# A change to a kernel

A Trainium2 kernel in Tile for eight cores. Each change is traced through the code before it is run; then its result is given, and at the end why.

## The inputs

From the reference program:

~~~python
kernel_name = 'mk_audio_tower_d1_tok_aud1d512_r4_2ed2b3'
~~~

The reference program's inputs, by name, type and shape, before any split over the cores:

~~~text
x: bfloat16 [64, 5000]
L0_tok_weight: bfloat16 [16, 5000, 128]
L0_tok_bias: bfloat16 [16, 128]
L0_tok_mask: bfloat16 [5000, 128]
L0_attn_W_dq: bfloat16 [128, 64]
L0_attn_W_uq: bfloat16 [64, 128]
L0_attn_W_qr: bfloat16 [64, 16]
L0_attn_W_dkv: bfloat16 [128, 85]
L0_attn_W_ukv: bfloat16 [85, 256]
L0_attn_W_kr: bfloat16 [128, 16]
L0_attn_W_o: bfloat16 [128, 128]
L0_attn_q_ln_g: bfloat16 [64]
L0_attn_q_ln_b: bfloat16 [64]
L0_attn_kv_ln_g: bfloat16 [85]
L0_attn_kv_ln_b: bfloat16 [85]
L0_ffn_gate_w: bfloat16 [64, 128]
L0_ffn_w1: bfloat16 [64, 128, 64]
L0_ffn_w3: bfloat16 [64, 128, 64]
L0_ffn_w2: bfloat16 [64, 64, 128]
L0_ffn_sw1: bfloat16 [128, 128]
L0_ffn_sw3: bfloat16 [128, 128]
L0_ffn_sw2: bfloat16 [128, 128]
~~~

## The kernel

This version passes the check below.

~~~python
import ml_dtypes
import numpy as np
from concourse import mybir, bass
A = ("core_a", "core_b", "hbm")
BF = mybir.dt.bfloat16
F32 = mybir.dt.float32
I32 = mybir.dt.int32
OP = mybir.AluOpType
ACT = mybir.ActivationFunctionType
AX = mybir.AxisListType
NEG = -1e30
SC = 1.0 / np.sqrt(18.0)
def input_shard_spec():
    return {
        "x": (None, A),
        "L0_tok_weight": (None, A, None),
        "L0_tok_mask": (A, None),
    }
def _tables():
    t = np.arange(128)
    pos = t % 16
    q = t[:, None] % 32
    k = np.arange(32)[None, :]
    allowed = (q // 16 == k // 16) & (k <= q)
    mb = np.where(allowed, 0.0, NEG).astype(np.float32)
    ut = (t[:, None] < t[None, :]).astype(np.float32)
    sel = np.zeros((128, 128), np.float32)
    for e in range(16):
        sel[e] = (pos == e)
    bt = np.concatenate([mb, mb, ut, sel], 1)
    qt = np.ones((128, 128), np.float32)
    for p in range(128):
        c = p % 32
        if c in (16, 17):
            qt[p] = np.cos(pos)
        elif c in (18, 19):
            qt[p] = np.sin(pos)
    ft = np.concatenate([qt, np.cos(pos)[:, None], np.sin(pos)[:, None]], 1)
    place = np.zeros((32, 384), np.float32)
    for h in range(8):
        for c in range(2):
            place[2 * h + c, 32 * h + 16 + c] = 1.0
            place[16 + 2 * h + c, 32 * h + 18 + c] = 1.0
    low = np.zeros((8, 8 * 128), np.float32)
    for r in range(8):
        low[:r, r * 128:(r + 1) * 128] = 1.0
    b = ml_dtypes.bfloat16
    return bt.astype(b), ft.astype(np.float32), place.astype(b), low.astype(b)
def kernel(tc, ins, outs):
    nc = tc.nc
    out = outs[0]
    W = ins["L0_tok_weight"]
    bt_np, ft_np, place_np, low_np = _tables()
    bt_d = nc.inline_tensor(bt_np)
    ft_d = nc.inline_tensor(ft_np)
    place_d = nc.inline_tensor(place_np)
    low_d = nc.inline_tensor(low_np)
    pid = nc.sync.partition_id()
    ET = mybir.EngineType
    CH = [2, 2, 2, 2, 2, 2, 2, 1, 1]
    with tc.sbuf_pool(name="sb", bufs=1) as sb, \
         tc.psum_pool(name="psh", bufs=1) as psh, \
         tc.psum_pool(name="psm", bufs=2) as psm, \
         tc.manual_schedule(engines={ET.PE, ET.Activation, ET.DVE, ET.SP}):
        def T(shape, dt, name):
            return sb.tile(shape, dt, name=name)
        def misc(dt=F32):
            t = psm.tile([128, 512], F32, name="m")
            return t[:] if dt == F32 else t[:].bitcast(BF)
        dummy = psh.tile([128, 512], F32, name="dummy")
        h_ps = psh.tile([128, 512], F32, name="h")
        h = h_ps[:, 0:128]
        zt = T([128, 128], BF, "zt")
        nc.vector.memset(zt[:], 0.0)
        def warm(n, cols=128):
            r = zt[:] if cols == 128 else zt[:].unsqueeze(1).broadcast_to([128, cols // 128, 128])
            for _ in range(n):
                nc.tensor.matmul(dummy[:, 0:cols], lhsT=zt[:], rhs=r, start=True, stop=True, skip_group_check=True)
        ident = T([128, 128], BF, "ident")
        nc.gpsimd.memset(ident[:], 1.0)
        nc.gpsimd.affine_select(ident[:], ident[:], pattern=[[-1, 128]], compare_op=OP.is_equal,
                                fill=0.0, base=0, channel_multiplier=1)
        ident = ident[:]
        xs = T([64, 625], BF, "xs")
        mk = T([125, 640], BF, "mk")
        nc.sync.dma_start(out=xs[:], in_=ins["x"][:, :])
        nc.scalar.dma_start(out=mk[:], in_=ins["L0_tok_mask"].rearrange("(p j) d -> p (j d)", p=125))
        nc.scalar.preload_act_table_set("natural_log_exp_and_others")
        wt = []
        e0 = 0
        for c, n in enumerate(CH):
            w = T([125, n, 640], BF, "w%d" % c)
            nc.sync.dma_start(out=w[:], in_=W[e0:e0 + n].rearrange("e (p j) d -> p e (j d)", p=125))
            wt.append(w)
            e0 += n
        wraw = T([128, 213], BF, "wraw")
        kr = T([128, 16], BF, "kr")
        ukv = T([85, 256], BF, "ukv")
        uq = T([64, 128], BF, "uq")
        qr = T([64, 16], BF, "qr")
        wo = T([128, 128], BF, "wo")
        gw = T([64, 128], BF, "gw")
        bias = T([16, 128], BF, "bias")
        gbq = T([64, 2], BF, "gbq")
        gbk = T([117, 2], BF, "gbk")
        sw1 = T([128, 128], BF, "sw1")
        sw3 = T([128, 128], BF, "sw3")
        sw2 = T([128, 128], BF, "sw2")
        bt = T([128, 320], BF, "bt")
        ft = T([128, 130], F32, "ft")
        wkr = T([117, 384], BF, "wkr")
        low = T([8, 128], BF, "low")
        nc.gpsimd.memset(gbk[:, 0:1], 1.0)
        nc.gpsimd.memset(gbk[:, 1:2], 0.0)
        pq = nc.gpsimd
        pq.dma_start(out=gbq[:, 0:1], in_=ins["L0_attn_q_ln_g"].rearrange("(p o) -> p o", o=1))
        pq.dma_start(out=gbq[:, 1:2], in_=ins["L0_attn_q_ln_b"].rearrange("(p o) -> p o", o=1))
        pq.dma_start(out=gbk[0:85, 0:1], in_=ins["L0_attn_kv_ln_g"].rearrange("(p o) -> p o", o=1))
        pq.dma_start(out=gbk[0:85, 1:2], in_=ins["L0_attn_kv_ln_b"].rearrange("(p o) -> p o", o=1))
        pq.dma_start(out=kr[:], in_=ins["L0_attn_W_kr"][:, :])
        pq.dma_start(out=qr[:], in_=ins["L0_attn_W_qr"][:, :])
        pq.dma_start(out=bias[:], in_=ins["L0_tok_bias"][:, :])
        pq.dma_start(out=wkr[85:117, :], in_=place_d[:, :])
        dq = nc.sync
        dq.dma_start(out=wraw[:, 0:64], in_=ins["L0_attn_W_dq"][:, :])
        dq.dma_start(out=wraw[:, 64:149], in_=ins["L0_attn_W_dkv"][:, :])
        dq.dma_start(out=ukv[:], in_=ins["L0_attn_W_ukv"][:, :])
        dq.dma_start(out=uq[:], in_=ins["L0_attn_W_uq"][:, :])
        dq.dma_start(out=bt[:], in_=bt_d[:, :])
        dq.dma_start(out=ft[:], in_=ft_d[:, :])
        dq.dma_start(out=wo[:], in_=ins["L0_attn_W_o"][:, :])
        dq.dma_start(out=gw[:], in_=ins["L0_ffn_gate_w"][:, :])
        mb2 = bt[:, 0:64]
        ut = bt[:, 64:192]
        sel = bt[0:16, 192:320]
        qtab = ft[:, 0:128]
        shift = T([128, 128], BF, "shift")
        nc.gpsimd.memset(shift[:], 1.0)
        nc.gpsimd.affine_select(shift[:], shift[:], pattern=[[-1, 128]], compare_op=OP.is_equal,
                                fill=0.0, base=1, channel_multiplier=1)
        zq = T([128, 65], BF, "zq")
        zk = T([128, 118], BF, "zk")
        vv = T([128, 8, 17], BF, "vv")
        G = T([128, 128], BF, "G")
        ones = T([128, 1], BF, "ones")
        eps = T([128, 1], F32, "eps")
        wqr = T([64, 8, 32], BF, "wqr")
        nc.gpsimd.memset(zq[:, 0:1], 1.0)
        nc.gpsimd.memset(zk[:, 0:1], 1.0)
        nc.gpsimd.memset(vv[:, :, 16:17], 1.0)
        nc.gpsimd.memset(G[:], 0.0)
        nc.gpsimd.memset(ones[:], 1.0)
        nc.gpsimd.memset(eps[:], 1e-5)
        nc.gpsimd.memset(wqr[:], 0.0)
        nc.gpsimd.memset(wkr[0:85, :], 0.0)
        cent = T([128, 128], BF, "cent")
        nc.vector.tensor_scalar(cent[:], ident, -1.0 / 128, None, op0=OP.add)
        warm(4, 512)
        xT = T([125, 5, 64], BF, "xT")
        xtp = misc(BF)
        for j in range(5):
            nc.tensor.transpose(xtp[0:125, 64 * j:64 * j + 64], xs[:, j:j + 621:5], ident[0:64, 0:64])
        nc.vector.tensor_copy(xT[:].rearrange("p a b -> p (a b)"), xtp[0:125, 0:320])
        warm(5, 512)
        mine = T([64, 16, 128], BF, "mine")
        aq = T([64, 65], BF, "aq")
        ak = T([117, 118], BF, "ak")
        gbf = T([117, 4], F32, "gbf")
        esel = T([128, 64, 32], BF, "esel")
        krp = kr[:].rearrange("p (h c) -> p h c", c=2)
        def pairs(lo):
            return wraw[:, lo:lo + 16].rearrange("p (h c) -> p h c", c=2)
        e0 = 0
        with tc.psum_pool(name="psw", bufs=4) as psw:
            for c, n in enumerate(CH):
                nc.vector.tensor_tensor(wt[c][:], wt[c][:], mk[:].unsqueeze(1).broadcast_to([125, n, 640]), op=OP.mult)
                acc = psw.tile([64, 512], F32, name="acc")
                for j in range(5):
                    nc.tensor.matmul(acc[:, 0:128 * n], lhsT=xT[:, j, :], rhs=wt[c][:, :, 128 * j:128 * j + 128],
                                     start=(j == 0), stop=(j == 4))
                nc.scalar.copy(mine[:, e0:e0 + n, :].rearrange("p a b -> p (a b)"), acc[:, 0:128 * n])
                e0 += n
                if c == 1:
                    nc.scalar.copy(esel[:, 0:32, :], ident[:, 0:32].unsqueeze(2).broadcast_to([128, 32, 32]))
                if c == 2:
                    nc.scalar.copy(esel[:, 32:64, :], ident[:, 32:64].unsqueeze(2).broadcast_to([128, 32, 32]))
                if c == 5:
                    nc.vector.tensor_copy(gbf[0:64, 0:2], gbq[:])
                    nc.vector.tensor_copy(gbf[:, 2:4], gbk[:])
                    nc.vector.tensor_scalar(aq[:], shift[0:64, 0:65], gbf[0:64, 0:1], None, op0=OP.mult)
                    nc.vector.tensor_copy(aq[:, 0:1], gbq[:, 1:2])
                    nc.vector.tensor_scalar(ak[:], shift[0:117, 0:118], gbf[:, 2:3], None, op0=OP.mult)
                    nc.vector.tensor_copy(ak[:, 0:1], gbk[:, 1:2])
                if c == 6:
                    nc.vector.tensor_copy(wraw[:, 149:165], kr[:])
                    nc.vector.tensor_copy(pairs(165)[:, :, 0:1], krp[:, :, 1:2])
                    nc.vector.tensor_scalar(pairs(165)[:, :, 1:2], krp[:, :, 0:1], -1.0, None, op0=OP.mult)
                    nc.vector.tensor_scalar(wraw[:, 181:197], wraw[:, 165:181], -1.0, None, op0=OP.mult)
                    nc.vector.tensor_copy(wraw[:, 197:213], kr[:])
        every = T([128, 8, 128], BF, "every")
        with tc.collective(replica_groups=[list(range(8))], shared_outs=[every[:]], sems=1) as cc:
            (recv,) = cc.sems
            inc = cc.remote_dma_broadcast_einops(every[:], mine[:].rearrange("p e d -> p (e d)"), remote_sem=recv,
                                                 rearrange="R (S b) (e p) -> S (b e) R p", sizes={"e": 16})
            cc.wait_inc(recv, inc, acquire=[every[:]])
        w1 = [T([128, 16, 64], BF, "w1_%d" % i) for i in range(4)]
        w3 = [T([128, 16, 64], BF, "w3_%d" % i) for i in range(4)]
        w2 = [T([128, 4, 256], BF, "w2_%d" % i) for i in range(4)]
        nc.gpsimd.tensor_copy(w1[0][0:1, 0, 0:1], mine[0:1, 15, 0:1])
        for i in range(4):
            nc.sync.dma_start(out=w1[i][:], in_=ins["L0_ffn_w1"][16 * i:16 * i + 16].rearrange("e d h -> d e h"))
            nc.sync.dma_start(out=w3[i][:], in_=ins["L0_ffn_w3"][16 * i:16 * i + 16].rearrange("e d h -> d e h"))
            nc.sync.dma_start(out=w2[i][:], in_=ins["L0_ffn_w2"][16 * i:16 * i + 16].rearrange(
                "e (h j) d -> (e h) (j d)", j=2).rearrange("(g p) f -> p g f", p=128))
            if i == 0:
                nc.sync.dma_start(out=sw1[:], in_=ins["L0_ffn_sw1"][:, :])
                nc.sync.dma_start(out=sw3[:], in_=ins["L0_ffn_sw3"][:, :])
                nc.sync.dma_start(out=sw2[:], in_=ins["L0_ffn_sw2"][:, :])
                nc.sync.dma_start(out=low[:], in_=low_d[:, bass.ds(pid * 128, 128)])
        nc.gpsimd.tensor_copy(wqr[:, :, 0:16], uq[:].rearrange("p (h c) -> p h c", c=16))
        qr3 = qr[:].rearrange("p (h c) -> p h c", c=2)
        nc.gpsimd.tensor_copy(wqr[:, :, 16:18], qr3)
        nc.gpsimd.tensor_copy(wqr[:, :, 18:20], qr3)
        nc.gpsimd.tensor_copy(wkr[0:85, 0:256].rearrange("p (h c) -> p h c", c=32)[:, :, 0:16],
                              ukv[:, 0:128].rearrange("p (h c) -> p h c", c=16))
        nc.gpsimd.tensor_copy(wkr[0:85, 256:384], ukv[:, 128:256])
        wpp = misc()
        nc.tensor.matmul(wpp[:, 0:213], lhsT=cent[:], rhs=wraw[:], start=True, stop=True)
        wp = T([128, 213], BF, "wp")
        rs = T([128, 2], F32, "rs")
        nc.vector.reduce_sum(rs[:, 0:1], wpp[:, 0:64], axis=AX.X)
        nc.vector.reduce_sum(rs[:, 1:2], wpp[:, 64:149], axis=AX.X)
        nc.vector.tensor_scalar(rs[:, 0:1], rs[:, 0:1], 1.0 / 64, None, op0=OP.mult)
        nc.vector.tensor_scalar(rs[:, 1:2], rs[:, 1:2], 1.0 / 85, None, op0=OP.mult)
        nc.scalar.copy(wp[:, 149:213], wpp[:, 149:213])
        nc.vector.tensor_scalar(wp[:, 0:64], wpp[:, 0:64], rs[:, 0:1], None, op0=OP.subtract)
        nc.vector.tensor_scalar(wp[:, 64:149], wpp[:, 64:149], rs[:, 1:2], None, op0=OP.subtract)
        wqp = misc()
        nc.tensor.matmul(wqp[0:65, 0:256], lhsT=aq[:], rhs=wqr[:].rearrange("p h c -> p (h c)"), start=True, stop=True)
        wq = T([65, 256], BF, "wq")
        nc.scalar.activation(wq[:], wqp[0:65, 0:256], ACT.Copy, scale=float(SC))
        wkp = misc()
        nc.tensor.matmul(wkp[0:118, 0:384], lhsT=ak[:], rhs=wkr[:], start=True, stop=True)
        wk = T([118, 384], BF, "wk")
        nc.scalar.copy(wk[:], wkp[0:118, 0:384])
        warm(8)
        htp = misc()
        nc.tensor.matmul(htp[:, 0:128], lhsT=bias[:], rhs=sel, start=True, stop=False)
        for r in range(8):
            nc.tensor.matmul(htp[:, 0:128], lhsT=every[:, r, :], rhs=ident, start=False, stop=(r == 7))
        hT = T([128, 128], BF, "hT")
        nc.vector.tensor_copy(hT[:], htp[:, 0:128])
        nc.tensor.matmul(h, lhsT=sel, rhs=bias[:], start=True, stop=False, skip_group_check=True)
        def hsum(a, b):
            for r in range(a, b):
                nc.tensor.matmul(h, lhsT=ident, rhs=every[:, r, :], start=False, stop=False, skip_group_check=True)
        hsum(0, 5)
        up = misc()
        nc.tensor.matmul(up[:, 0:213], lhsT=hT[:], rhs=wp[:], start=True, stop=True)
        hsum(5, 8)
        warm(6)
        st = T([128, 3, 6], F32, "st")
        mv = T([128, 3, 2], F32, "mv")
        nc.vector.bn_stats(st[:, 0, :], up[:, 0:64])
        nc.vector.bn_stats(st[:, 1, :], up[:, 64:149])
        nc.vector.bn_stats(st[:, 2, :], h)
        nc.vector.bn_aggr(mv[:, 2, :], st[:, 2, :])
        e1 = T([128, 1], F32, "e1")
        vr = T([128, 3], F32, "vr")
        rr = T([128, 3], F32, "rr")
        nc.vector.bn_aggr(mv[:, 0, :], st[:, 0, :])
        nc.vector.bn_aggr(mv[:, 1, :], st[:, 1, :])
        nc.vector.tensor_scalar(vr[:, 2:3], mv[:, 2, 1:2], 1e-5, None, op0=OP.add)
        nc.vector.tensor_scalar(e1[:], mv[:, 2, 1:2], 1e-5, 1e-5, op0=OP.add, op1=OP.mult)
        nc.vector.tensor_scalar(vr[:, 0:2], mv[:, 0:2, 1], e1[:, 0:1], None, op0=OP.add)
        nc.scalar.activation(rr[:], vr[:], ACT.Ln)
        nc.scalar.activation(rr[:], rr[:], ACT.Exp, scale=-0.5)
        t1 = T([128, 32], F32, "t1")
        xr = T([128, 32], F32, "xr")
        nc.vector.tensor_scalar(t1[:], up[:, 149:181], ft[:, 128:129], None, op0=OP.mult)
        nc.vector.scalar_tensor_tensor(xr[:], up[:, 181:213], ft[:, 129:130], t1[:], op0=OP.mult, op1=OP.add)
        nc.vector.tensor_scalar(zk[:, 1:86], up[:, 64:149], rr[:, 1:2], None, op0=OP.mult)
        nc.scalar.activation(zq[:, 1:65], up[:, 0:64], ACT.Copy, scale=rr[:, 0:1])
        nc.vector.tensor_scalar(zk[:, 86:118], xr[:], rr[:, 2:3], None, op0=OP.mult)
        ztp = misc(BF)
        nc.tensor.transpose(ztp[0:118, 128:256], zk[:], ident)
        nc.tensor.transpose(ztp[0:65, 0:128], zq[:], ident)
        warm(3)
        zqT = T([65, 128], BF, "zqT")
        zkT = T([118, 128], BF, "zkT")
        nc.vector.tensor_copy(zkT[:], ztp[0:118, 128:256])
        nc.vector.tensor_copy(zqT[:], ztp[0:65, 0:128])
        qT = T([128, 2, 128], BF, "qT")
        kT = T([128, 2, 128], BF, "kT")
        with tc.psum_pool(name="pss", bufs=1) as pss:
            sc = pss.tile([128, 4, 512], F32, name="sc")
            for hp in range(4):
                nc.tensor.matmul(sc[:, hp, 0:64], lhsT=ident, rhs=mb2, start=True, stop=False, skip_group_check=True)
            kp = misc()
            qp = misc()
            for g in range(2):
                nc.tensor.matmul(kp[:, 128 * g:128 * g + 128], lhsT=wk[:, 128 * g:128 * g + 128], rhs=zkT[:], start=True, stop=True)
            for g in range(2):
                nc.tensor.matmul(qp[:, 128 * g:128 * g + 128], lhsT=wq[:, 128 * g:128 * g + 128], rhs=zqT[:], start=True, stop=True)
            nc.scalar.copy(kT[:].rearrange("p g t -> p (g t)"), kp[:, 0:256])
            nc.vector.tensor_tensor(qT[:], qp[:, 0:256].rearrange("p (g t) -> p g t", g=2),
                                    qtab.unsqueeze(1).broadcast_to([128, 2, 128]), op=OP.mult)
            vp = misc()
            nc.tensor.matmul(vp[:, 0:128], lhsT=zkT[:], rhs=wk[:, 256:384], start=True, stop=True)
            warm(4)
            for hg in range(2):
                for g in range(4):
                    for hp in range(4):
                        nc.tensor.matmul(sc[32 * g:32 * g + 32, hp, 32 * hg:32 * hg + 32],
                                         lhsT=qT[32 * hp:32 * hp + 32, hg, 32 * g:32 * g + 32],
                                         rhs=kT[32 * hp:32 * hp + 32, hg, 32 * g:32 * g + 32],
                                         start=False, stop=True, skip_group_check=True)
            nc.scalar.copy(vv[:, :, 0:16], vp[:, 0:128].rearrange("p (h c) -> p h c", c=16))
            s4 = sc[:, :, 0:64].rearrange("p a (b k) -> p a b k", b=2)
            mx = T([128, 4, 2], F32, "mx")
            nc.vector.reduce_max(mx[:], s4, axis=AX.X)
            sh = T([128, 4, 2, 32], F32, "sh")
            nc.vector.tensor_tensor(sh[:], s4, mx[:].unsqueeze(3).broadcast_to([128, 4, 2, 32]), op=OP.subtract)
        tp = misc(BF)
        nc.tensor.transpose(tp[:, 0:128], wo[:], ident)
        nc.tensor.transpose(tp[:, 128:192], gw[:], ident[0:64, 0:64])
        warm(16)
        wog = T([128, 192], BF, "wog")
        pe = T([128, 256], BF, "pe")
        nc.scalar.activation(pe[:], sh[:].rearrange("p a b k -> p (a b k)"), ACT.Exp)
        nc.vector.tensor_copy(wog[:], tp[:, 0:192])
        woT = wog[:, 0:128]
        gT = wog[:, 128:192]
        pT = T([128, 256], BF, "pT")
        nc.vector.transpose(pT[:], pe[:])
        op_ = misc()
        o3 = op_[:, 0:136].rearrange("p (h c) -> p h c", c=17)
        for hp in range(4):
            for hg in range(2):
                hh = 4 * hg + hp
                for g in range(4):
                    nc.tensor.matmul(o3[32 * g:32 * g + 32, hh, :],
                                     lhsT=pT[32 * g:32 * g + 32, (hp * 2 + hg) * 32:(hp * 2 + hg) * 32 + 32],
                                     rhs=vv[32 * g:32 * g + 32, hh, :], start=True, stop=True)
        warm(6)
        rec = T([128, 8, 1], F32, "rec")
        nc.vector.reciprocal(rec[:], o3[:, :, 16:17])
        ob = T([128, 8, 16], BF, "ob")
        nc.vector.tensor_tensor(ob[:], o3[:, :, 0:16], rec[:].broadcast_to([128, 8, 16]), op=OP.mult)
        otp = misc(BF)
        nc.tensor.transpose(otp[:, 0:128], ob[:].rearrange("p h c -> p (h c)"), ident)
        warm(3)
        oT = T([128, 128], BF, "oT")
        nc.vector.tensor_copy(oT[:], otp[:, 0:128])
        nc.tensor.matmul(h, lhsT=oT[:], rhs=woT, start=False, stop=False, skip_group_check=True)
        warm(16)
        st2 = T([128, 6], F32, "st2")
        mv2 = T([128, 2], F32, "mv2")
        nc.vector.bn_stats(st2[:], h)
        nc.vector.bn_aggr(mv2[:], st2[:])
        r2 = T([128, 1], F32, "r2")
        nc.scalar.activation(r2[:], mv2[:, 1:2], ACT.Ln, bias=eps[:])
        nc.scalar.activation(r2[:], r2[:], ACT.Exp, scale=-0.5)
        nc.scalar.preload_act_table_set("silu_and_others")
        hc = T([128, 128], BF, "hc")
        nc.vector.tensor_scalar(hc[:], h, mv2[:, 0:1], None, op0=OP.subtract)
        dg = T([128, 128], BF, "dg")
        nc.vector.tensor_scalar(dg[:], ident, r2[:, 0:1], None, op0=OP.mult)
        xtp2 = misc()
        nc.tensor.matmul(xtp2[:, 0:128], lhsT=hc[:], rhs=dg[:], start=True, stop=True)
        warm(4)
        x2T = T([128, 128], BF, "x2T")
        nc.vector.tensor_copy(x2T[:], xtp2[:, 0:128])
        lg = misc()
        nc.tensor.matmul(lg[:, 0:64], lhsT=x2T[:], rhs=gT, start=True, stop=True)
        sg = T([128, 64], F32, "sg")
        nc.scalar.activation(sg[:], lg[:, 0:64], ACT.Tanh, scale=0.5)
        nc.vector.tensor_scalar(sg[:], sg[:], 0.5, 0.5, op0=OP.mult, op1=OP.add)
        m8 = T([128, 8], F32, "m8")
        nc.vector.max(m8[:], sg[:])
        slm = T([128, 64], BF, "slm")
        nc.vector.tensor_scalar(slm[:], sg[:], m8[:, 1:2], None, op0=OP.is_ge)
        gs = T([128, 1], F32, "gs")
        cnt = T([1, 64], BF, "cnt")
        call = T([8, 64], BF, "call")
        val = T([128, 64], F32, "val")
        GT = T([128, 128], BF, "GT")
        tv = T([128, 33, 128], BF, "tv")
        gb = T([128, 16, 128], BF, "gb")
        with tc.psum_pool(name="psf", bufs=2) as psf:
            def gate_up(k, n, l1, l3, dst, act_c=False):
                a_ps = psf.tile([128, 512], F32, name="a")
                c_ps = psf.tile([128, 512], F32, name="c")
                for i in range(n):
                    nc.tensor.matmul(a_ps[:, 128 * i:128 * i + 128], lhsT=l1(i), rhs=x2T[:], start=True, stop=True)
                for i in range(n):
                    nc.tensor.matmul(c_ps[:, 128 * i:128 * i + 128], lhsT=l3(i), rhs=x2T[:], start=True, stop=True)
                s = T([128, 512], BF, "s%d" % k)
                nc.scalar.activation(s[:, 0:128 * n], a_ps[:, 0:128 * n], ACT.Silu)
                if act_c:
                    c_sb = T([128, 512], BF, "c%d" % k)
                    nc.scalar.copy(c_sb[:, 0:128 * n], c_ps[:, 0:128 * n])
                    nc.vector.tensor_tensor(dst, s[:, 0:128 * n], c_sb[:, 0:128 * n], op=OP.mult)
                else:
                    nc.vector.tensor_tensor(dst, s[:, 0:128 * n], c_ps[:, 0:128 * n], op=OP.mult)
            def wcol(w, q, i):
                g = 2 * q + i // 2
                t = w[g // 4]
                e0 = 4 * (g % 4)
                return t[:].rearrange("d e h -> d (e h)")[:, 64 * e0 + i % 2:64 * e0 + 256:2]
            def gu(q, act_c=False):
                gate_up(q, 4, lambda i: wcol(w1, q, i), lambda i: wcol(w3, q, i),
                        tv[:, 4 * q:4 * q + 4, :].rearrange("p a b -> p (a b)"), act_c)
            def gbank(b):
                g_ps = misc()
                for i in range(4):
                    g = 4 * b + i
                    nc.tensor.matmul(g_ps[:, 128 * i:128 * i + 128],
                                     lhsT=esel[:, 4 * g:4 * g + 4, :].rearrange("p e h -> p (e h)"),
                                     rhs=GT[:], start=True, stop=True)
                nc.scalar.copy(gb[:, 4 * b:4 * b + 4, :].rearrange("p a b -> p (a b)"), g_ps)
            def gmul(q, eng):
                tq = tv[:, 4 * q:4 * q + 4, :].rearrange("p (a j) t -> p a j t", j=2)
                eng.tensor_tensor(tq, tq, gb[:, 2 * q:2 * q + 2, :].unsqueeze(2).broadcast_to([128, 2, 2, 128]), op=OP.mult)
            def down(q):
                for i in range(4):
                    g = 2 * q + i // 2
                    nc.tensor.matmul(h, lhsT=tv[:, 4 * q + i, :], rhs=w2[g // 4][:, g % 4, 128 * (i % 2):128 * (i % 2) + 128],
                                     start=False, stop=(q == 7 and i == 3), skip_group_check=True)
            cp = misc()
            gate_up(8, 1, lambda i: sw1[:], lambda i: sw3[:], tv[:, 32, :])
            nc.tensor.matmul(cp[0:1, 0:64], lhsT=ones[:], rhs=slm[:], start=True, stop=True)
            nc.scalar.copy(cnt[:], cp[0:1, 0:64])
            with tc.collective(replica_groups=[list(range(8))], shared_outs=[call[:]], sems=1) as cc:
                (recv,) = cc.sems
                inc = cc.remote_dma_broadcast_einops(call[:], cnt[:], remote_sem=recv, repeat="R p f -> S (R p) f")
                cc.wait_inc(recv, inc, acquire=[call[:]])
            gu(0)
            nc.tensor.matmul(h, lhsT=tv[:, 32, :], rhs=sw2[:], start=False, stop=False, skip_group_check=True)
            nc.vector.tensor_scalar(gs[:], m8[:, 0:1], m8[:, 1:2], 1e-20, op0=OP.add, op1=OP.add)
            nc.vector.reciprocal(gs[:], gs[:])
            nc.vector.tensor_scalar(sg[:], sg[:], gs[:, 0:1], 2.5, op0=OP.mult, op1=OP.mult)
            pp = misc()
            nc.tensor.matmul(pp[:, 0:64], lhsT=ut, rhs=slm[:], start=True, stop=False)
            gu(1)
            gu(2)
            gu(3)
            nc.tensor.matmul(pp[:, 0:64], lhsT=low[:], rhs=call[:], start=False, stop=True)
            nc.vector.scalar_tensor_tensor(val[:], pp[:, 0:64], 256.0, slm[:], op0=OP.is_lt, op1=OP.mult)
            nc.vector.tensor_tensor(G[:, 0:64], val[:], sg[:], op=OP.mult)
            gtp = misc(BF)
            nc.tensor.transpose(gtp[:, 0:128], G[:], ident)
            nc.vector.tensor_copy(GT[:], gtp[:, 0:128])
            gu(4)
            gbank(0)
            gbank(1)
            gmul(0, nc.vector)
            gmul(1, nc.gpsimd)
            gu(5)
            gbank(2)
            down(0)
            gmul(2, nc.vector)
            gmul(3, nc.gpsimd)
            gu(6)
            gbank(3)
            down(1)
            down(2)
            gmul(4, nc.vector)
            gmul(5, nc.vector)
            gu(7)
            down(3)
            down(4)
            down(5)
            gmul(6, nc.vector)
            down(6)
            gmul(7, nc.vector)
            down(7)
        ho = T([128, 128], BF, "ho")
        nc.vector.tensor_copy(ho[:], h)
        fin = T([128, 1024], BF, "fin")
        with tc.collective(replica_groups=[list(range(8))], shared_outs=[fin[:]], sems=1) as cc:
            (recv,) = cc.sems
            inc = cc.remote_dma_broadcast_einops(fin[:], ho[:], remote_sem=recv, repeat="R (a b) c -> S (R a) (b c)", sizes={"b": 8})
            cc.wait_inc(recv, inc, acquire=[fin[:]])
        nc.sync.dma_start(out=out[:, :, :].rearrange("b e p -> (b e p)").rearrange("(p f) -> p f", p=128), in_=fin[:])
~~~

## The check

Each version is built for the chip and then run in the instruction-level simulator with its race detector on. The run must end, and the outputs must be finite and agree with the reference within bounds. A version can fail by a data race, a semaphore race, a deadlock, NaN or inf, wrong values, a read of memory that it has not written, or a refusal by the build. The simulator fills memory that was never written with NaN and refuses most reads of bytes that still belong to an earlier tile. Tile gives a tile its slot at its first write; tiles of one tag take their slots in the order in which the code first writes them, while other ready work may be reordered; a deadlock over slots is found when the kernel is built.

## Change 1, to the kernel above

~~~diff
--- before.py
+++ after.py
@@ -24,10 +24,7 @@
     allowed = (q // 16 == k // 16) & (k <= q)
     mb = np.where(allowed, 0.0, NEG).astype(np.float32)
     ut = (t[:, None] < t[None, :]).astype(np.float32)
-    sel = np.zeros((128, 128), np.float32)
-    for e in range(16):
-        sel[e] = (pos == e)
-    bt = np.concatenate([mb, mb, ut, sel], 1)
+    bt = np.concatenate([mb, mb, ut], 1)
     qt = np.ones((128, 128), np.float32)
     for p in range(128):
         c = p % 32
@@ -61,7 +58,7 @@
     with tc.sbuf_pool(name="sb", bufs=1) as sb, \
          tc.psum_pool(name="psh", bufs=1) as psh, \
          tc.psum_pool(name="psm", bufs=2) as psm, \
-         tc.manual_schedule(engines={ET.PE, ET.Activation, ET.DVE, ET.SP}):
+         tc.manual_schedule(engines={ET.PE, ET.Activation, ET.DVE, ET.SP, ET.Pool}):
         def T(shape, dt, name):
             return sb.tile(shape, dt, name=name)
         def misc(dt=F32):
@@ -83,8 +80,6 @@
         ident = ident[:]
         xs = T([64, 625], BF, "xs")
         mk = T([125, 640], BF, "mk")
-        nc.sync.dma_start(out=xs[:], in_=ins["x"][:, :])
-        nc.scalar.dma_start(out=mk[:], in_=ins["L0_tok_mask"].rearrange("(p j) d -> p (j d)", p=125))
         nc.scalar.preload_act_table_set("natural_log_exp_and_others")
         wt = []
         e0 = 0
@@ -93,6 +88,9 @@
             nc.sync.dma_start(out=w[:], in_=W[e0:e0 + n].rearrange("e (p j) d -> p e (j d)", p=125))
             wt.append(w)
             e0 += n
+            if c == 0:
+                nc.sync.dma_start(out=mk[:], in_=ins["L0_tok_mask"].rearrange("(p j) d -> p (j d)", p=125))
+                nc.sync.dma_start(out=xs[:], in_=ins["x"][:, :])
         wraw = T([128, 213], BF, "wraw")
         kr = T([128, 16], BF, "kr")
         ukv = T([85, 256], BF, "ukv")
@@ -100,26 +98,49 @@
         qr = T([64, 16], BF, "qr")
         wo = T([128, 128], BF, "wo")
         gw = T([64, 128], BF, "gw")
-        bias = T([16, 128], BF, "bias")
+        bias = T([128, 128], BF, "bias")
         gbq = T([64, 2], BF, "gbq")
         gbk = T([117, 2], BF, "gbk")
         sw1 = T([128, 128], BF, "sw1")
         sw3 = T([128, 128], BF, "sw3")
         sw2 = T([128, 128], BF, "sw2")
-        bt = T([128, 320], BF, "bt")
+        bt = T([128, 192], BF, "bt")
         ft = T([128, 130], F32, "ft")
         wkr = T([117, 384], BF, "wkr")
         low = T([8, 128], BF, "low")
-        nc.gpsimd.memset(gbk[:, 0:1], 1.0)
-        nc.gpsimd.memset(gbk[:, 1:2], 0.0)
+        shift = T([128, 128], BF, "shift")
+        zq = T([128, 65], BF, "zq")
+        zk = T([128, 118], BF, "zk")
+        vv = T([128, 8, 17], BF, "vv")
+        G = T([128, 128], BF, "G")
+        ones = T([128, 1], BF, "ones")
+        eps = T([128, 1], F32, "eps")
+        wqr = T([64, 8, 32], BF, "wqr")
+        aq = T([64, 65], BF, "aq")
+        ak = T([117, 118], BF, "ak")
+        gbf = T([117, 4], F32, "gbf")
         pq = nc.gpsimd
+        pq.memset(bias[:], 0.0)
+        pq.dma_start(out=bias[0:16, :], in_=ins["L0_tok_bias"][:, :])
+        pq.memset(gbk[:, 0:1], 1.0)
+        pq.memset(gbk[:, 1:2], 0.0)
+        pq.memset(shift[:], 1.0)
+        pq.affine_select(shift[:], shift[:], pattern=[[-1, 128]], compare_op=OP.is_equal,
+                         fill=0.0, base=1, channel_multiplier=1)
+        pq.memset(zq[:, 0:1], 1.0)
+        pq.memset(zk[:, 0:1], 1.0)
+        pq.memset(vv[:, :, 16:17], 1.0)
+        pq.memset(G[:], 0.0)
+        pq.memset(ones[:], 1.0)
+        pq.memset(eps[:], 1e-5)
+        pq.memset(wqr[:], 0.0)
+        pq.memset(wkr[0:85, :], 0.0)
         pq.dma_start(out=gbq[:, 0:1], in_=ins["L0_attn_q_ln_g"].rearrange("(p o) -> p o", o=1))
         pq.dma_start(out=gbq[:, 1:2], in_=ins["L0_attn_q_ln_b"].rearrange("(p o) -> p o", o=1))
         pq.dma_start(out=gbk[0:85, 0:1], in_=ins["L0_attn_kv_ln_g"].rearrange("(p o) -> p o", o=1))
         pq.dma_start(out=gbk[0:85, 1:2], in_=ins["L0_attn_kv_ln_b"].rearrange("(p o) -> p o", o=1))
         pq.dma_start(out=kr[:], in_=ins["L0_attn_W_kr"][:, :])
         pq.dma_start(out=qr[:], in_=ins["L0_attn_W_qr"][:, :])
-        pq.dma_start(out=bias[:], in_=ins["L0_tok_bias"][:, :])
         pq.dma_start(out=wkr[85:117, :], in_=place_d[:, :])
         dq = nc.sync
         dq.dma_start(out=wraw[:, 0:64], in_=ins["L0_attn_W_dq"][:, :])
@@ -132,40 +153,17 @@
         dq.dma_start(out=gw[:], in_=ins["L0_ffn_gate_w"][:, :])
         mb2 = bt[:, 0:64]
         ut = bt[:, 64:192]
-        sel = bt[0:16, 192:320]
         qtab = ft[:, 0:128]
-        shift = T([128, 128], BF, "shift")
-        nc.gpsimd.memset(shift[:], 1.0)
-        nc.gpsimd.affine_select(shift[:], shift[:], pattern=[[-1, 128]], compare_op=OP.is_equal,
-                                fill=0.0, base=1, channel_multiplier=1)
-        zq = T([128, 65], BF, "zq")
-        zk = T([128, 118], BF, "zk")
-        vv = T([128, 8, 17], BF, "vv")
-        G = T([128, 128], BF, "G")
-        ones = T([128, 1], BF, "ones")
-        eps = T([128, 1], F32, "eps")
-        wqr = T([64, 8, 32], BF, "wqr")
-        nc.gpsimd.memset(zq[:, 0:1], 1.0)
-        nc.gpsimd.memset(zk[:, 0:1], 1.0)
-        nc.gpsimd.memset(vv[:, :, 16:17], 1.0)
-        nc.gpsimd.memset(G[:], 0.0)
-        nc.gpsimd.memset(ones[:], 1.0)
-        nc.gpsimd.memset(eps[:], 1e-5)
-        nc.gpsimd.memset(wqr[:], 0.0)
-        nc.gpsimd.memset(wkr[0:85, :], 0.0)
         cent = T([128, 128], BF, "cent")
         nc.vector.tensor_scalar(cent[:], ident, -1.0 / 128, None, op0=OP.add)
-        warm(4, 512)
+        warm(5, 512)
         xT = T([125, 5, 64], BF, "xT")
         xtp = misc(BF)
         for j in range(5):
             nc.tensor.transpose(xtp[0:125, 64 * j:64 * j + 64], xs[:, j:j + 621:5], ident[0:64, 0:64])
-        nc.vector.tensor_copy(xT[:].rearrange("p a b -> p (a b)"), xtp[0:125, 0:320])
-        warm(5, 512)
-        mine = T([64, 16, 128], BF, "mine")
-        aq = T([64, 65], BF, "aq")
-        ak = T([117, 118], BF, "ak")
-        gbf = T([117, 4], F32, "gbf")
+        nc.scalar.copy(xT[:].rearrange("p a b -> p (a b)"), xtp[0:125, 0:320])
+        bias8 = T([128, 128], BF, "bias8")
+        mine = T([128, 64, 16], BF, "mine")
         esel = T([128, 64, 32], BF, "esel")
         krp = kr[:].rearrange("p (h c) -> p h c", c=2)
         def pairs(lo):
@@ -174,39 +172,39 @@
         with tc.psum_pool(name="psw", bufs=4) as psw:
             for c, n in enumerate(CH):
                 nc.vector.tensor_tensor(wt[c][:], wt[c][:], mk[:].unsqueeze(1).broadcast_to([125, n, 640]), op=OP.mult)
-                acc = psw.tile([64, 512], F32, name="acc")
-                for j in range(5):
-                    nc.tensor.matmul(acc[:, 0:128 * n], lhsT=xT[:, j, :], rhs=wt[c][:, :, 128 * j:128 * j + 128],
-                                     start=(j == 0), stop=(j == 4))
-                nc.scalar.copy(mine[:, e0:e0 + n, :].rearrange("p a b -> p (a b)"), acc[:, 0:128 * n])
+                if c == 1:
+                    nc.vector.tensor_scalar(bias8[:], bias[:], 0.125, None, op0=OP.mult)
+                acc = psw.tile([128, 512], F32, name="acc")
+                for i in range(n):
+                    for j in range(5):
+                        nc.tensor.matmul(acc[:, 64 * i:64 * i + 64], lhsT=wt[c][:, i, 128 * j:128 * j + 128], rhs=xT[:, j, :],
+                                         start=(j == 0), stop=False, skip_group_check=True)
+                    nc.tensor.matmul(acc[:, 64 * i:64 * i + 64], lhsT=bias8[:], rhs=ident[:, e0 + i:e0 + i + 1].broadcast_to([128, 64]),
+                                     start=False, stop=True, skip_group_check=True)
+                warm(4 if n == 2 else 2)
+                nc.scalar.copy(mine[:, :, e0:e0 + n], acc[:, 0:64 * n].rearrange("p (e b) -> p b e", e=n))
                 e0 += n
                 if c == 1:
                     nc.scalar.copy(esel[:, 0:32, :], ident[:, 0:32].unsqueeze(2).broadcast_to([128, 32, 32]))
-                if c == 2:
+                if c == 3:
                     nc.scalar.copy(esel[:, 32:64, :], ident[:, 32:64].unsqueeze(2).broadcast_to([128, 32, 32]))
-                if c == 5:
-                    nc.vector.tensor_copy(gbf[0:64, 0:2], gbq[:])
-                    nc.vector.tensor_copy(gbf[:, 2:4], gbk[:])
-                    nc.vector.tensor_scalar(aq[:], shift[0:64, 0:65], gbf[0:64, 0:1], None, op0=OP.mult)
-                    nc.vector.tensor_copy(aq[:, 0:1], gbq[:, 1:2])
-                    nc.vector.tensor_scalar(ak[:], shift[0:117, 0:118], gbf[:, 2:3], None, op0=OP.mult)
-                    nc.vector.tensor_copy(ak[:, 0:1], gbk[:, 1:2])
-                if c == 6:
-                    nc.vector.tensor_copy(wraw[:, 149:165], kr[:])
-                    nc.vector.tensor_copy(pairs(165)[:, :, 0:1], krp[:, :, 1:2])
-                    nc.vector.tensor_scalar(pairs(165)[:, :, 1:2], krp[:, :, 0:1], -1.0, None, op0=OP.mult)
-                    nc.vector.tensor_scalar(wraw[:, 181:197], wraw[:, 165:181], -1.0, None, op0=OP.mult)
-                    nc.vector.tensor_copy(wraw[:, 197:213], kr[:])
         every = T([128, 8, 128], BF, "every")
         with tc.collective(replica_groups=[list(range(8))], shared_outs=[every[:]], sems=1) as cc:
             (recv,) = cc.sems
-            inc = cc.remote_dma_broadcast_einops(every[:], mine[:].rearrange("p e d -> p (e d)"), remote_sem=recv,
-                                                 rearrange="R (S b) (e p) -> S (b e) R p", sizes={"e": 16})
+            inc = cc.remote_dma_broadcast_einops(every[:], mine[:].rearrange("p b e -> p (b e)"), remote_sem=recv,
+                                                 rearrange="R p (S f) -> S p R f")
+            w1 = [T([128, 16, 64], BF, "w1_%d" % i) for i in range(4)]
+            w3 = [T([128, 16, 64], BF, "w3_%d" % i) for i in range(4)]
+            w2 = [T([128, 4, 256], BF, "w2_%d" % i) for i in range(4)]
+            nc.gpsimd.tensor_copy(w1[0][0:1, 0, 0:1], mine[0:1, 0, 15:16])
+            nc.gpsimd.tensor_copy(wkr[0:85, 0:256].rearrange("p (h c) -> p h c", c=32)[:, :, 0:16],
+                                  ukv[:, 0:128].rearrange("p (h c) -> p h c", c=16))
+            nc.gpsimd.tensor_copy(wkr[0:85, 256:384], ukv[:, 128:256])
+            nc.gpsimd.tensor_copy(wqr[:, :, 0:16], uq[:].rearrange("p (h c) -> p h c", c=16))
+            qr3 = qr[:].rearrange("p (h c) -> p h c", c=2)
+            nc.gpsimd.tensor_copy(wqr[:, :, 16:18], qr3)
+            nc.gpsimd.tensor_copy(wqr[:, :, 18:20], qr3)
             cc.wait_inc(recv, inc, acquire=[every[:]])
-        w1 = [T([128, 16, 64], BF, "w1_%d" % i) for i in range(4)]
-        w3 = [T([128, 16, 64], BF, "w3_%d" % i) for i in range(4)]
-        w2 = [T([128, 4, 256], BF, "w2_%d" % i) for i in range(4)]
-        nc.gpsimd.tensor_copy(w1[0][0:1, 0, 0:1], mine[0:1, 15, 0:1])
         for i in range(4):
             nc.sync.dma_start(out=w1[i][:], in_=ins["L0_ffn_w1"][16 * i:16 * i + 16].rearrange("e d h -> d e h"))
             nc.sync.dma_start(out=w3[i][:], in_=ins["L0_ffn_w3"][16 * i:16 * i + 16].rearrange("e d h -> d e h"))
@@ -217,13 +215,18 @@
                 nc.sync.dma_start(out=sw3[:], in_=ins["L0_ffn_sw3"][:, :])
                 nc.sync.dma_start(out=sw2[:], in_=ins["L0_ffn_sw2"][:, :])
                 nc.sync.dma_start(out=low[:], in_=low_d[:, bass.ds(pid * 128, 128)])
-        nc.gpsimd.tensor_copy(wqr[:, :, 0:16], uq[:].rearrange("p (h c) -> p h c", c=16))
-        qr3 = qr[:].rearrange("p (h c) -> p h c", c=2)
-        nc.gpsimd.tensor_copy(wqr[:, :, 16:18], qr3)
-        nc.gpsimd.tensor_copy(wqr[:, :, 18:20], qr3)
-        nc.gpsimd.tensor_copy(wkr[0:85, 0:256].rearrange("p (h c) -> p h c", c=32)[:, :, 0:16],
-                              ukv[:, 0:128].rearrange("p (h c) -> p h c", c=16))
-        nc.gpsimd.tensor_copy(wkr[0:85, 256:384], ukv[:, 128:256])
+        nc.vector.tensor_copy(wraw[:, 149:165], kr[:])
+        nc.vector.tensor_copy(pairs(165)[:, :, 0:1], krp[:, :, 1:2])
+        nc.vector.tensor_scalar(pairs(165)[:, :, 1:2], krp[:, :, 0:1], -1.0, None, op0=OP.mult)
+        nc.vector.tensor_scalar(pairs(181)[:, :, 0:1], krp[:, :, 1:2], -1.0, None, op0=OP.mult)
+        nc.vector.tensor_copy(pairs(181)[:, :, 1:2], krp[:, :, 0:1])
+        nc.vector.tensor_copy(wraw[:, 197:213], kr[:])
+        nc.vector.tensor_copy(gbf[0:64, 0:2], gbq[:])
+        nc.vector.tensor_copy(gbf[:, 2:4], gbk[:])
+        nc.vector.tensor_scalar(ak[:], shift[0:117, 0:118], gbf[:, 2:3], None, op0=OP.mult)
+        nc.vector.tensor_copy(ak[:, 0:1], gbk[:, 1:2])
+        nc.vector.tensor_scalar(aq[:], shift[0:64, 0:65], gbf[0:64, 0:1], None, op0=OP.mult)
+        nc.vector.tensor_copy(aq[:, 0:1], gbq[:, 1:2])
         wpp = misc()
         nc.tensor.matmul(wpp[:, 0:213], lhsT=cent[:], rhs=wraw[:], start=True, stop=True)
         wp = T([128, 213], BF, "wp")
@@ -232,56 +235,53 @@
         nc.vector.reduce_sum(rs[:, 1:2], wpp[:, 64:149], axis=AX.X)
         nc.vector.tensor_scalar(rs[:, 0:1], rs[:, 0:1], 1.0 / 64, None, op0=OP.mult)
         nc.vector.tensor_scalar(rs[:, 1:2], rs[:, 1:2], 1.0 / 85, None, op0=OP.mult)
-        nc.scalar.copy(wp[:, 149:213], wpp[:, 149:213])
         nc.vector.tensor_scalar(wp[:, 0:64], wpp[:, 0:64], rs[:, 0:1], None, op0=OP.subtract)
         nc.vector.tensor_scalar(wp[:, 64:149], wpp[:, 64:149], rs[:, 1:2], None, op0=OP.subtract)
+        nc.vector.tensor_copy(wp[:, 149:213], wpp[:, 149:213])
+        wkp = misc()
+        nc.tensor.matmul(wkp[0:118, 0:384], lhsT=ak[:], rhs=wkr[:], start=True, stop=True)
+        wk = T([118, 384], BF, "wk")
+        nc.scalar.copy(wk[:], wkp[0:118, 0:384])
         wqp = misc()
         nc.tensor.matmul(wqp[0:65, 0:256], lhsT=aq[:], rhs=wqr[:].rearrange("p h c -> p (h c)"), start=True, stop=True)
         wq = T([65, 256], BF, "wq")
         nc.scalar.activation(wq[:], wqp[0:65, 0:256], ACT.Copy, scale=float(SC))
-        wkp = misc()
-        nc.tensor.matmul(wkp[0:118, 0:384], lhsT=ak[:], rhs=wkr[:], start=True, stop=True)
-        wk = T([118, 384], BF, "wk")
-        nc.scalar.copy(wk[:], wkp[0:118, 0:384])
-        warm(8)
-        htp = misc()
-        nc.tensor.matmul(htp[:, 0:128], lhsT=bias[:], rhs=sel, start=True, stop=False)
+        tp = misc(BF)
+        nc.tensor.transpose(tp[:, 0:128], wo[:], ident)
+        nc.tensor.transpose(tp[:, 128:192], gw[:], ident[0:64, 0:64])
+        wog = T([128, 192], BF, "wog")
+        nc.scalar.copy(wog[:], tp[:, 0:192])
+        woT = wog[:, 0:128]
+        gT = wog[:, 128:192]
+        warm(6)
         for r in range(8):
-            nc.tensor.matmul(htp[:, 0:128], lhsT=every[:, r, :], rhs=ident, start=False, stop=(r == 7))
-        hT = T([128, 128], BF, "hT")
-        nc.vector.tensor_copy(hT[:], htp[:, 0:128])
-        nc.tensor.matmul(h, lhsT=sel, rhs=bias[:], start=True, stop=False, skip_group_check=True)
-        def hsum(a, b):
-            for r in range(a, b):
-                nc.tensor.matmul(h, lhsT=ident, rhs=every[:, r, :], start=False, stop=False, skip_group_check=True)
-        hsum(0, 5)
+            nc.tensor.matmul(h, lhsT=every[:, r, :], rhs=ident, start=(r == 0), stop=False, skip_group_check=True)
         up = misc()
-        nc.tensor.matmul(up[:, 0:213], lhsT=hT[:], rhs=wp[:], start=True, stop=True)
-        hsum(5, 8)
-        warm(6)
+        for r in range(8):
+            nc.tensor.matmul(up[:, 0:213], lhsT=every[:, r, :], rhs=wp[:], start=(r == 0), stop=(r == 7))
+        warm(10)
         st = T([128, 3, 6], F32, "st")
         mv = T([128, 3, 2], F32, "mv")
+        e1 = T([128, 1], F32, "e1")
+        rr = T([128, 3], F32, "rr")
+        t1 = T([128, 32], F32, "t1")
+        xr = T([128, 32], F32, "xr")
+        nc.vector.bn_stats(st[:, 2, :], h)
+        nc.vector.bn_aggr(mv[:, 2, :], st[:, 2, :])
+        nc.vector.tensor_scalar(e1[:], mv[:, 2, 1:2], 1e-5, 1e-5, op0=OP.add, op1=OP.mult)
+        nc.scalar.activation(rr[:, 2:3], mv[:, 2, 1:2], ACT.Ln, bias=eps[:])
+        nc.scalar.activation(rr[:, 2:3], rr[:, 2:3], ACT.Exp, scale=-0.5)
         nc.vector.bn_stats(st[:, 0, :], up[:, 0:64])
         nc.vector.bn_stats(st[:, 1, :], up[:, 64:149])
-        nc.vector.bn_stats(st[:, 2, :], h)
-        nc.vector.bn_aggr(mv[:, 2, :], st[:, 2, :])
-        e1 = T([128, 1], F32, "e1")
-        vr = T([128, 3], F32, "vr")
-        rr = T([128, 3], F32, "rr")
         nc.vector.bn_aggr(mv[:, 0, :], st[:, 0, :])
         nc.vector.bn_aggr(mv[:, 1, :], st[:, 1, :])
-        nc.vector.tensor_scalar(vr[:, 2:3], mv[:, 2, 1:2], 1e-5, None, op0=OP.add)
-        nc.vector.tensor_scalar(e1[:], mv[:, 2, 1:2], 1e-5, 1e-5, op0=OP.add, op1=OP.mult)
-        nc.vector.tensor_scalar(vr[:, 0:2], mv[:, 0:2, 1], e1[:, 0:1], None, op0=OP.add)
-        nc.scalar.activation(rr[:], vr[:], ACT.Ln)
-        nc.scalar.activation(rr[:], rr[:], ACT.Exp, scale=-0.5)
-        t1 = T([128, 32], F32, "t1")
-        xr = T([128, 32], F32, "xr")
+        nc.scalar.activation(rr[:, 0:2], mv[:, 0:2, 1], ACT.Ln, bias=e1[:])
+        nc.scalar.activation(rr[:, 0:2], rr[:, 0:2], ACT.Exp, scale=-0.5)
         nc.vector.tensor_scalar(t1[:], up[:, 149:181], ft[:, 128:129], None, op0=OP.mult)
         nc.vector.scalar_tensor_tensor(xr[:], up[:, 181:213], ft[:, 129:130], t1[:], op0=OP.mult, op1=OP.add)
+        nc.vector.tensor_scalar(zk[:, 86:118], xr[:], rr[:, 2:3], None, op0=OP.mult)
         nc.vector.tensor_scalar(zk[:, 1:86], up[:, 64:149], rr[:, 1:2], None, op0=OP.mult)
         nc.scalar.activation(zq[:, 1:65], up[:, 0:64], ACT.Copy, scale=rr[:, 0:1])
-        nc.vector.tensor_scalar(zk[:, 86:118], xr[:], rr[:, 2:3], None, op0=OP.mult)
         ztp = misc(BF)
         nc.tensor.transpose(ztp[0:118, 128:256], zk[:], ident)
         nc.tensor.transpose(ztp[0:65, 0:128], zq[:], ident)
@@ -321,16 +321,9 @@
             nc.vector.reduce_max(mx[:], s4, axis=AX.X)
             sh = T([128, 4, 2, 32], F32, "sh")
             nc.vector.tensor_tensor(sh[:], s4, mx[:].unsqueeze(3).broadcast_to([128, 4, 2, 32]), op=OP.subtract)
-        tp = misc(BF)
-        nc.tensor.transpose(tp[:, 0:128], wo[:], ident)
-        nc.tensor.transpose(tp[:, 128:192], gw[:], ident[0:64, 0:64])
         warm(16)
-        wog = T([128, 192], BF, "wog")
         pe = T([128, 256], BF, "pe")
         nc.scalar.activation(pe[:], sh[:].rearrange("p a b k -> p (a b k)"), ACT.Exp)
-        nc.vector.tensor_copy(wog[:], tp[:, 0:192])
-        woT = wog[:, 0:128]
-        gT = wog[:, 128:192]
         pT = T([128, 256], BF, "pT")
         nc.vector.transpose(pT[:], pe[:])
         op_ = misc()
@@ -422,11 +415,11 @@
             def gmul(q, eng):
                 tq = tv[:, 4 * q:4 * q + 4, :].rearrange("p (a j) t -> p a j t", j=2)
                 eng.tensor_tensor(tq, tq, gb[:, 2 * q:2 * q + 2, :].unsqueeze(2).broadcast_to([128, 2, 2, 128]), op=OP.mult)
-            def down(q):
+            def down(q, last=False):
                 for i in range(4):
                     g = 2 * q + i // 2
                     nc.tensor.matmul(h, lhsT=tv[:, 4 * q + i, :], rhs=w2[g // 4][:, g % 4, 128 * (i % 2):128 * (i % 2) + 128],
-                                     start=False, stop=(q == 7 and i == 3), skip_group_check=True)
+                                     start=False, stop=(last and i == 3), skip_group_check=True)
             cp = misc()
             gate_up(8, 1, lambda i: sw1[:], lambda i: sw3[:], tv[:, 32, :])
             nc.tensor.matmul(cp[0:1, 0:64], lhsT=ones[:], rhs=slm[:], start=True, stop=True)
@@ -435,51 +428,55 @@
                 (recv,) = cc.sems
                 inc = cc.remote_dma_broadcast_einops(call[:], cnt[:], remote_sem=recv, repeat="R p f -> S (R p) f")
                 cc.wait_inc(recv, inc, acquire=[call[:]])
-            gu(0)
-            nc.tensor.matmul(h, lhsT=tv[:, 32, :], rhs=sw2[:], start=False, stop=False, skip_group_check=True)
+            gu(0, True)
             nc.vector.tensor_scalar(gs[:], m8[:, 0:1], m8[:, 1:2], 1e-20, op0=OP.add, op1=OP.add)
-            nc.vector.reciprocal(gs[:], gs[:])
-            nc.vector.tensor_scalar(sg[:], sg[:], gs[:, 0:1], 2.5, op0=OP.mult, op1=OP.mult)
             pp = misc()
             nc.tensor.matmul(pp[:, 0:64], lhsT=ut, rhs=slm[:], start=True, stop=False)
-            gu(1)
+            gu(1, True)
+            nc.vector.reciprocal(gs[:], gs[:])
             gu(2)
             gu(3)
+            nc.vector.tensor_scalar(sg[:], sg[:], gs[:, 0:1], 2.5, op0=OP.mult, op1=OP.mult)
+            gu(4)
             nc.tensor.matmul(pp[:, 0:64], lhsT=low[:], rhs=call[:], start=False, stop=True)
             nc.vector.scalar_tensor_tensor(val[:], pp[:, 0:64], 256.0, slm[:], op0=OP.is_lt, op1=OP.mult)
             nc.vector.tensor_tensor(G[:, 0:64], val[:], sg[:], op=OP.mult)
+            gu(5)
             gtp = misc(BF)
             nc.tensor.transpose(gtp[:, 0:128], G[:], ident)
-            nc.vector.tensor_copy(GT[:], gtp[:, 0:128])
-            gu(4)
+            nc.scalar.copy(GT[:], gtp[:, 0:128])
             gbank(0)
+            gu(6)
             gbank(1)
             gmul(0, nc.vector)
             gmul(1, nc.gpsimd)
-            gu(5)
             gbank(2)
+            nc.tensor.matmul(h, lhsT=tv[:, 32, :], rhs=sw2[:], start=False, stop=False, skip_group_check=True)
             down(0)
+            gu(7)
             gmul(2, nc.vector)
             gmul(3, nc.gpsimd)
-            gu(6)
             gbank(3)
-            down(1)
             down(2)
             gmul(4, nc.vector)
+            down(1)
+            down(4)
             gmul(5, nc.vector)
-            gu(7)
-            down(3)
-            down(4)
             down(5)
             gmul(6, nc.vector)
+            down(3)
             down(6)
             gmul(7, nc.vector)
-            down(7)
+            down(7, True)
         ho = T([128, 128], BF, "ho")
         nc.vector.tensor_copy(ho[:], h)
-        fin = T([128, 1024], BF, "fin")
-        with tc.collective(replica_groups=[list(range(8))], shared_outs=[fin[:]], sems=1) as cc:
-            (recv,) = cc.sems
-            inc = cc.remote_dma_broadcast_einops(fin[:], ho[:], remote_sem=recv, repeat="R (a b) c -> S (R a) (b c)", sizes={"b": 8})
-            cc.wait_inc(recv, inc, acquire=[fin[:]])
-        nc.sync.dma_start(out=out[:, :, :].rearrange("b e p -> (b e p)").rearrange("(p f) -> p f", p=128), in_=fin[:])
+        fin = [T([64, 1024], BF, "fin%d" % k) for k in range(2)]
+        o4 = out[:, :, :].rearrange("b e p -> (b e p)").rearrange("(r k a f) -> k r a f", r=8, k=2, a=8)
+        with tc.collective(replica_groups=[list(range(8))], shared_outs=[f[:] for f in fin], sems=2) as cc:
+            for k in range(2):
+                inc = cc.remote_dma_broadcast_einops(fin[k][:], ho[64 * k:64 * k + 64, :], remote_sem=cc.sems[k],
+                                                     repeat="R (a b) c -> S (R a) (b c)", sizes={"b": 8})
+            for k in range(2):
+                cc.wait_inc(cc.sems[k], inc, acquire=[fin[k][:]])
+        for k in range(2):
+            nc.sync.dma_start(out=o4[k].rearrange("r a f -> (r a) f") if False else o4[k], in_=fin[k][:])
~~~

### Trace

1. The hunks, in order.
   - `_tables`: `sel` is dropped and `bt` becomes 192 columns wide.
   - `manual_schedule`: `ET.Pool` is added.
   - Loads: `mk` and `xs` move to the SP queue after `wt[0]`. `bias` becomes [128,128]. The Pool memsets are regrouped.
   - Before the loop: `warm(5, 512)`; the `xT` copy goes to ACT; `bias8` [128,128] is new; `mine` becomes [128,64,16].
   - Token loop: `bias8` is scaled at `c == 1`; `acc` becomes [128,512] with swapped operands plus a bias matmul; a `warm` is added and the second `esel` copy moves.
   - Collective 1: a new einops pattern, with Pool copies placed before its wait.
   - `wraw`, `aq`, `ak` move behind the loop, and `wkp`, `wqp`, `tp` are reordered.
   - `h` and `up` are both summed directly from `every`; the `rr` chain is split.
   - FFN: a new order of `gu`, `gbank`, `gmul`, `down`, with `act_c` for two of them.
   - Output: two `fin` tiles and two semaphores.

2. Tables. `np.concatenate([mb, mb, ut], 1)` gives 32+32+128 = 192 columns, which equals `T([128, 192], BF, "bt")`. `mb2` is 0:64 and `ut` is 64:192. Does any later line still use `sel`? Its three users (the slice of `bt`, the `htp` matmul and the first `h` matmul) are all removed. Closed.

3. Loads and Pool order. `pq.memset(bias[:], 0.0)` precedes the DMA into `bias[0:16, :]`, so all 128 rows hold values. `gbk` is set to 1 and 0 before its DMAs. `wkr[0:85]` is cleared before the copies, and rows 85:117 come from `place_d`, which are other partitions. On SP nothing waits for another engine until `w1[0]`, whose DMA follows a Pool copy that waits for `mine`. `mine` needs only loads queued earlier on SP, so no cycle forms.

4. `acc` shapes. `lhsT=wt[c][:, i, 128*j:...]` is [125,128] and `rhs=xT[:, j, :]` is [125,64], so the output is 128 partitions by 64 columns. With n = 2 the columns used are 0:64 and 64:128. Does the `start` of i = 1 harm i = 0? The Trainium skill's PSUM page states that a `first_mm` clears bits over the bank, not data. Group 0 has already issued its last matmul, and MATMULs complete in program order. Closed.

5. Bias algebra. `rhs=ident[:, e0 + i:e0 + i + 1].broadcast_to([128, 64])` selects row e of `bias8`, giving `bias8[e, d]` for every batch column. Eight cores at 0.125 each sum to the bias, and scaling by 0.125 is a power of two. The arithmetic is right, provided `bias8` holds its values.

6. Who writes `bias8` before the first read? The allocation is `bias8 = T([128, 128], BF, "bias8")`, which writes nothing. The one writer is
   `if c == 1: nc.vector.tensor_scalar(bias8[:], bias[:], 0.125, None, op0=OP.mult)`.
   The readers are in every trip: `nc.tensor.matmul(..., lhsT=bias8[:], ...)`.
   - Trip c = 0, n = 2, e0 = 0: DVE multiplies `wt[0]`. The `c == 1` test is false, so `bias8` is not written. PE runs i = 0, j = 0..4, and then the bias matmul reads all 128x128 of `bias8`. i = 1 does the same with column 1.
   - Trip c = 1, e0 = 2: DVE multiplies `wt[1]`, and only here writes `bias8`. The PE reads of this trip are properly ordered behind it.
   - Trip c = 7, n = 1, e0 = 15: the read is fine.
   So two matmuls of trip 0 precede the only write in traced order.

7. Can the write be pulled ahead of those two reads? Tile tracks RAW, WAR and WAW from the accesses in the order traced. At trip 0 no earlier writer exists, so the reads get no RAW edge; the later DVE write becomes a WAR successor of them. PE and DVE are both in `manual_schedule`, whose name implies the order as written. Does another tile named "bias8" supply the bytes? None is declared, and the pool has `bufs=1`. The suspicion holds: trip 0 reads bytes no instruction has written.

8. What those bytes would do. The simulator fills unwritten memory with NaN, so an unrefused read would put NaN in `acc[:, 0:128]`, then in `mine[:, :, 0:2]`, then in `every` on all cores. The read itself comes first. A tile read before the first write that gives it a slot might instead be caught as a build problem or a stall; the printed code does not settle which message appears.

9. Collective 1. `mine` as "p (b e)" is [128,1024]; "R p (S f) -> S p R f" with S = 8 gives f = 128, with token = 16*b + e on the receiving core. `every[:, r, :]` is now [d, token], so `lhsT=every[:, r, :]` against `ident` gives h[token, d], and against `wp` gives `up` directly. The `wkr` and `wqr` copies stand before `cc.wait_inc`, and their sources were queued earlier. Closed.

10. `wraw` and `rr`. `pairs(181)` becomes (-kr1, kr0), the negation of `pairs(165)` = (kr1, -kr0), as before. `Ln` with `bias=eps[:]` and `bias=e1[:]` replaces the separate additions in `vr`; both biases are [128,1] pointer operands written beforehand.

11. Tag "m", two slots: xtp, wpp, wkp, wqp, tp, up, ztp, kp, qp, vp. Each third tile waits on readers already traced: `wqp` on the DVE reads of `wpp`, `tp` on the `wk` copy, `kp` on the readers of `up`. In the FFN `pp` is held through `gu(4)`, but those calls use only `psf`. `gtp` takes the slot of `cp`, and `gbank(0)` that of `pp` after `val`. No slot cycle.

12. FFN order. `gbank(b)` fills gb 4b:4b+4 and `gmul(q)` reads 2q:2q+2: q = 0,1 need bank 0; 2,3 need 1; 4,5 need 2; 6,7 need 3. All precede. Each `down(q)` follows its `gmul(q)`, and `down(7, True)` is last. `gu(7)` precedes `gmul(7)`. Closed.

13. Output. `ho[64*k:64*k+64]` splits into a = 8 rows of b = 8 tokens, and `fin[k]` has 8*8 = 64 partitions of 1024. `o4[k]` is [r, a, f] with the same element order. Each broadcast has its own semaphore, so one cannot fill the other's count.

14. Weighing. The rest of the rewrite holds up on paper. The fault of steps 6 and 7 is met in the first trip on every schedule: the bias matmul reads `bias8` one trip before its only write. The forecast is a failure by a read of never-written memory; NaN on the way or a build-time stall over the unplaced tile are the less likely labels.

Verdict before the run: it reads memory that it has not written, or goes out of bounds (chance of passing: 3 in 100).

### Result

The version read memory that it had not written, or went out of bounds.

~~~text
concourse.bass_interp.WorkerFailure: Worker process crashed during simulation: 1 (exit code 1), 2 (exit code 1), 3 (exit code 1), 4 (exit code 1), 5 (exit code 1), 6 (exit code 1), 7 (exit code 1), 8 (exit code 1)
Worker 1 raised RuntimeError: Attempt to read data for sbuf tensor bias8_213 (id: 49) accessed memory that's uninitialized
(The other workers' errors are in this exception's `raised`, and on stderr.)
~~~

## Trying a fix

Steps 6 and 7 found this fault: the message names `bias8_213`, the tile `bias8`, as uninitialized, because its write is tested by `c == 1` while trip 0 reads it. The repair must write it in traced order before the first bias matmul; no other printed tile has this slip.

~~~diff
--- before.py
+++ after.py
@@ -173,5 +173,5 @@
             for c, n in enumerate(CH):
                 nc.vector.tensor_tensor(wt[c][:], wt[c][:], mk[:].unsqueeze(1).broadcast_to([125, n, 640]), op=OP.mult)
-                if c == 1:
+                if c == 0:
                     nc.vector.tensor_scalar(bias8[:], bias[:], 0.125, None, op0=OP.mult)
                 acc = psw.tile([128, 512], F32, name="acc")
~~~

The DVE write of all of `bias8` now precedes every bias matmul in traced order, so each read waits for it. DVE now waits for `bias` in trip 0, but the Pool memset and DMA behind it depend on nothing in the loop, so no cycle forms. The build already accepted the output shapes. The remaining risk is a race or wrong value in the later collectives that the early stop hid; recounting found none. Chance of passing: 91 in 100.

The patched version passed the check.

The run confirms that writing all of `bias8` in trip 0, before the first bias matmul, cures the fault; the patched version was not run on a chip. No further fault showed in the check. The patch keeps the change whole; the write now waits for the `bias` load one trip earlier, ahead of the multiply of `wt[1]` on DVE. A write placed before the loop would also serve.

## Why change 1 failed

Dependencies follow the traced accesses: a read traced before a tile's only write has no producer to wait for, and the write can only come after it. Before the change no scaled copy existed; the `htp` and `h` matmuls read `bias` itself, behind its DMA.

A chip would be harmed too, by the code: the matmuls would load leftover SBUF bytes as weights, and experts 0 and 1 of `mine` would receive leftover data instead of an eighth of the bias, which is then broadcast to all cores (not run).

The trace in hindsight. Steps 6 and 7 decided it. The result settles step 8's doubt: the build went through, and the simulator refused the read itself, so neither a build-time stall nor NaN came first.

Step 3 is false in "`mine` needs only loads queued earlier on SP": through `bias8` it also needs `bias`, whose memset and load are on `pq`, and it needs `ident`, which Pool makes; these are issued on Pool before the copy into `w1[0]`, so its conclusion that no cycle forms still holds, and the patched version passed. Step 6 is false in "Trip c = 7, n = 1, e0 = 15": seven trips of two experts precede it, so e0 is 14 there, and 15 belongs to c = 8; the reads of both trips do follow the write. Step 11's list stops at `vp` and leaves out `op_`, `otp`, `xtp2` and `lg`, but what it states of the slots holds. Step 7's reading of `manual_schedule` rests on its name.

To carry over. When a preparation step is placed inside a loop under a trip condition, such as `if c == 1`, check that no earlier trip, and nothing earlier in the same trip, reads bytes that only this step writes.
